# A change to a kernel

A Trainium2 kernel in Tile. Each change is traced through the code before it is run; then its result is given, and at the end why.

## The kernel

This version passes the check below.

~~~python
import heapq
import math
from contextlib import ExitStack
import concourse.bass as bass
import concourse.tile as tile
from concourse import mybir
from concourse.masks import make_identity
from concourse._compat import with_exitstack
F32 = mybir.dt.float32
AF = mybir.ActivationFunctionType
ALU = mybir.AluOpType
AX = mybir.AxisListType
MAXT = 0.9999899864196777
A = math.atanh(MAXT)
EPS = 1e-7
EPS2 = EPS * EPS
LN_EPS = 1e-6
SCL = 2.0**-16
RSCL = 2.0**-8
SMALL = 0.25
TANH_M = 7.90531110763549805**2
TANH_A = [
    -2.76076847742355e-16, 2.00018790482477e-13, -8.60467152213735e-11, 5.12229709037114e-08,
    1.48572235717979e-05, 6.37261928875436e-04, 4.89352455891786e-03,
]
TANH_B = [1.19825839466702e-06, 1.18534705686654e-04, 2.26843463243900e-03, 4.89352518554385e-03]
def _beta(a, b):
    return math.exp(math.lgamma(a) + math.lgamma(b) - math.lgamma(a + b))
class Buf:
    def __init__(self, ap, tag, bufs, space):
        self.ap, self.tag, self.bufs, self.space = ap, tag, bufs, space
        self.psum = space == "psum"
        self.log = []
        self.users = 0
        self.seq = None
class Op:
    __slots__ = ("ways", "eng", "fn", "occ", "key", "deps", "bufs", "n", "start", "end", "nbytes")
class Plan:
    def __init__(self, nc, tc):
        self.nc, self.tc = nc, tc
        self.ops, self.byname, self.tags = [], {}, {}
        self.key = 0
        self.open = None
    def tile(self, pool, shape, tag, name, bufs, dtype=F32, space="sbuf"):
        ap = pool.tile(shape, dtype, tag=tag, name=name, bufs=bufs)
        b = Buf(ap, tag, bufs, space)
        self.byname[ap.tensor.name] = b
        t = self.tags.setdefault(tag, [])
        b.seq = len(t)
        t.append(b)
        return ap
    def region(self, ap):
        b = self.byname.get(ap.tensor.name)
        if b is None:
            return None
        dims = ap.ap
        step = dims[0][0]
        off = int(ap.offset)
        full = b.ap.ap[0][0]
        p0, lo = divmod(off, full)
        hi = lo + 1 + sum(s * (n - 1) for s, n in dims[1:])
        if b.psum:
            lo, hi = lo // 512 * 512, (hi + 511) // 512 * 512
        return b, p0, p0 + dims[0][1], lo, hi
    def add(self, ways, ins, outs, reserve=(), nbytes=0):
        if self.open is not None:
            (eng, fn, occ, lat, _), = ways
            assert eng == self.open[0]
            self.open[1].append(fn)
            self.open[2] += occ
            self.open[3].extend(ins)
            self.open[4].extend(outs)
            self.open[5] = lat
            return
        op = Op()
        op.ways, op.eng, op.key, op.nbytes = ways, ways[0][0], (self.key, len(self.ops)), nbytes
        op.deps, op.bufs, op.n, op.fn = set(), [], len(self.ops), None
        seen = set()
        for ap, write in [(a, False) for a in ins] + [(a, True) for a in outs]:
            r = self.region(ap)
            if r is None:
                continue
            b, p0, p1, lo, hi = r
            if b.tag in ("ja", "jd"):
                continue
            for q0, q1, l, h, w, o in b.log:
                if o is not op and p0 < q1 and q0 < p1 and lo < h and l < hi:
                    if write or w or (b.psum and (len(ways) > 1 or len(o.ways) > 1 or o.eng != op.eng)):
                        op.deps.add(o)
            b.log.append((p0, p1, lo, hi, write, op))
            if id(b) not in seen:
                seen.add(id(b))
                op.bufs.append(b)
        for ap in reserve:
            b = self.byname[ap.tensor.name]
            if id(b) not in seen:
                seen.add(id(b))
                op.bufs.append(b)
        for b in op.bufs:
            b.users += 1
        self.ops.append(op)
    def group(self, eng, reserve=()):
        plan = self
        class G:
            def __enter__(self):
                plan.open = [eng, [], 0.0, [], [], 0.0]
            def __exit__(self, *a):
                e, fns, occ, ins, outs, lat = plan.open
                plan.open = None
                plan.add([(e, lambda: [f() for f in fns], occ, lat, False)], ins, outs, reserve)
        return G()
    def run(self):
        ops = self.ops
        users = {}
        waits = {}
        left = {}
        for o in ops:
            waits[o] = len(o.deps)
            for d in o.deps:
                users.setdefault(d, []).append(o)
        live = {t: 0 for t in self.tags}
        nxt = {t: 0 for t in self.tags}
        started = set()
        for t in self.tags.values():
            for b in t:
                left[b] = b.users
        engines = ["PE", "DVE", "ACT", "POOL", "SP"]
        ready = {e: [] for e in engines}
        free = {e: 0.0 for e in engines}
        held_by = {"DVE": 0.0, "POOL": 0.0}
        events = []
        seq = 0
        def offer(o):
            for w in o.ways:
                heapq.heappush(ready[w[0]], (o.key, o.n, o, w))
        for o in ops:
            if not waits[o]:
                offer(o)
        now, done, dma = 0.0, 0, 0.0
        order = []
        def room(o):
            for b in o.bufs:
                if b in started:
                    continue
                if b.psum or b.tag[0] == "j":
                    if live[b.tag] + sum(1 for c in o.bufs if c.tag == b.tag and c not in started) > b.bufs:
                        return False
                elif nxt[b.tag] != b.seq or live[b.tag] >= b.bufs:
                    return False
            return True
        while done < len(ops):
            progress = False
            for e in engines:
                if free[e] > now + 1e-9:
                    continue
                held, pick = [], None
                h = ready[e]
                other = {"DVE": "POOL", "POOL": "DVE"}.get(e)
                while h:
                    it = heapq.heappop(h)
                    if it[2].fn is not None:
                        continue
                    if not room(it[2]):
                        held.append(it)
                        continue
                    if e == "DVE" and it[3][4] and held_by[other] > now + 0.05:
                        if pick is None:
                            pick = it
                        else:
                            held.append(it)
                        if len(held) < 12:
                            continue
                        break
                    if pick is not None:
                        held.append(pick)
                    pick = it
                    break
                for it in held:
                    heapq.heappush(h, it)
                if pick is None:
                    continue
                o, (o.eng, o.fn, o.occ, lat, lock) = pick[2], pick[3]
                for b in o.bufs:
                    if b not in started:
                        started.add(b)
                        live[b.tag] += 1
                        nxt[b.tag] = max(nxt[b.tag], b.seq + 1)
                o.start = now
                if lock:
                    o.start = max(now, held_by[other])
                    held_by[e] = o.start + o.occ
                free[e] = o.start + o.occ
                if o.nbytes:
                    dma = max(dma, now + 2.0) + o.nbytes / 280e3
                    o.end = dma + 1.0
                else:
                    o.end = free[e] + lat
                order.append(o)
                seq += 1
                heapq.heappush(events, (o.end, seq, 0, o))
                heapq.heappush(events, (free[e], seq, 1, None))
                progress = True
            if progress:
                continue
            if not events:
                stuck = [(o.key, o.eng, [(b.ap.tensor.name, b in started, live[b.tag]) for b in o.bufs]) for e in engines for _, _, o, _ in ready[e][:2]]
                held = {t: [b.ap.tensor.name for b in bs if b in started and left[b]] for t, bs in self.tags.items()}
                held = {t: h for t, h in held.items() if len(h) >= self.tags[t][0].bufs and len(self.tags[t]) > self.tags[t][0].bufs}
                raise RuntimeError(f"no order: {done} of {len(ops)}; {stuck} {held}")
            now = events[0][0]
            while events and events[0][0] <= now + 1e-9:
                _, _, kind, o = heapq.heappop(events)
                if kind:
                    continue
                done += 1
                for u in users.get(o, ()):
                    waits[u] -= 1
                    if not waits[u]:
                        offer(u)
                for b in o.bufs:
                    left[b] -= 1
                    if not left[b]:
                        live[b.tag] -= 1
        self.span = max(o.end for o in ops)
        self.order = order
        return order
    def issue(self):
        with self.tc.manual_schedule():
            for o in self.order:
                o.fn()
    @staticmethod
    def _n(ap):
        n = 1
        for s in ap.shape[1:]:
            n *= s
        return n
    def _ps(self, *aps):
        return any(self.byname[a.tensor.name].psum for a in aps if a.tensor.name in self.byname)
    def _dve(self, fn, n, rate, ins, lock, more=0.0):
        return ("DVE", fn, 0.068 + n / rate + more, 0.115, lock and not self._ps(*ins))
    def _pool(self, fn, occ):
        return ("POOL", fn, occ, 0.11, True)
    def _act_way(self, fn, n, more=0.0):
        return ("ACT", fn, 0.095 + n / 1240.0 + more, 0.13, False)
    def ts(self, out, in0, s1, s2=None, op0=ALU.mult, op1=None, eng="DVE"):
        n = self._n(out)
        ptr = [s for s in (s1, s2) if not isinstance(s, (int, float, type(None)))]
        kw = {} if op1 is None else {"op1": op1}
        ways = []
        for e in eng.split("/"):
            if e == "DVE":
                rate = 960.0 if self._ps(in0, out) else 1330.0
                fn = lambda: self.nc.vector.tensor_scalar(out, in0, s1, s2, op0, **kw)
                ways.append(self._dve(fn, n, rate, [in0, out], True, 0.025 * len(ptr) * (n > 64)))
            elif e == "POOL":
                if op1 is None:
                    fn = lambda: self.nc.gpsimd.tensor_scalar(out, in0, s1, 1.0, op0, ALU.mult)
                else:
                    fn = lambda: self.nc.gpsimd.tensor_scalar(out, in0, s1, s2, op0, op1)
                ways.append(self._pool(fn, 0.16 + n / 700.0))
            else:
                assert op0 == ALU.mult and op1 in (None, ALU.add)
                if op1 is None:
                    fn2 = lambda: self.nc.scalar.activation(out, in0, AF.Copy, scale=s1)
                else:
                    fn2 = lambda: self.nc.scalar.activation(out, in0, AF.Identity, scale=s1, bias=s2)
                ways.append(self._act_way(fn2, n, 0.05 * len(ptr)))
        self.add(ways, [in0] + ptr, [out])
    def tt(self, out, a, b, op, eng="DVE"):
        n = self._n(out)
        ways = []
        for e in eng.split("/"):
            if e == "DVE":
                fn = lambda: self.nc.vector.tensor_tensor(out, a, b, op)
                ways.append(self._dve(fn, n, 960.0, [a, b], True))
            else:
                fn2 = lambda: self.nc.gpsimd.tensor_tensor(out, a, b, op)
                ways.append(self._pool(fn2, 0.1 + n / 465.0))
        self.add(ways, [a, b], [out])
    def stt(self, out, a, s, b, op0, op1, accum=None):
        n = self._n(out)
        ptr = [] if isinstance(s, (int, float)) else [s]
        fn = lambda: self.nc.vector.scalar_tensor_tensor(
            out, a, s, b, op0, op1, **({} if accum is None else {"accum_out": accum})
        )
        more = 0.05 * len(ptr) * (n > 64) + (0.0 if accum is None else 0.07)
        self.add(
            [self._dve(fn, n, 960.0, [a, b], True, more)], [a, b] + ptr, [out] + ([] if accum is None else [accum])
        )
    def recip(self, out, a):
        n = self._n(out)
        self.add([self._dve(lambda: self.nc.vector.reciprocal(out, a), n, 150.0, [a], False)], [a], [out])
    def reduce(self, out, a):
        fn = lambda: self.nc.vector.tensor_reduce(out, a, AX.X, ALU.add)
        self.add([self._dve(fn, self._n(a), 960.0, [a], False)], [a], [out])
    def copy(self, out, a, eng="DVE"):
        n = self._n(out)
        ways = []
        for e in eng.split("/"):
            if e == "DVE":
                rate = 960.0 if self._ps(a) else 1330.0
                ways.append(self._dve(lambda: self.nc.vector.tensor_copy(out, a), n, rate, [a], True))
            else:
                ways.append(self._act_way(lambda: self.nc.scalar.activation(out, a, AF.Copy), n))
        self.add(ways, [a], [out])
    def bn(self, out, a):
        self.add([self._dve(lambda: self.nc.vector.bn_stats(out, a), self._n(a), 960.0, [a], False)], [a], [out])
    def act(self, out, a, func, scale=1.0, bias=None, accum=None):
        n = self._n(out)
        ptr = [s for s in (scale, bias) if s is not None and not isinstance(s, (int, float))]
        kw = {}
        if bias is not None:
            kw["bias"] = bias
        if accum is not None:
            kw["accum_out"] = accum
        fn = lambda: self.nc.scalar.activation(out, a, func, scale=scale, **kw)
        more = 0.04 * len(ptr) + (0.093 if accum is not None else 0.0)
        self.add([self._act_way(fn, n, more)], [a] + ptr, [out] + ([] if accum is None else [accum]))
    def mm(self, out, lhsT, rhs, start, stop):
        n, k = self._n(rhs), lhsT.shape[0]
        occ = 2 * max(n / 1200.0 + 0.002, 0.11) if k == 128 else 0.066 if k == 64 else 0.041
        fn = lambda: self.nc.tensor.matmul(out, lhsT=lhsT, rhs=rhs, start=start, stop=stop)
        self.add([("PE", fn, occ, 0.2, False)], [lhsT, rhs], [out])
    def tr(self, out, a, ident):
        self.add([("PE", lambda: self.nc.tensor.transpose(out, a, ident), 0.12, 0.2, False)], [a, ident], [out])
    def dma(self, out, in_, nbytes, after=None):
        fn = lambda: self.nc.sync.dma_start(out=out, in_=in_)
        self.add([("SP", fn, 0.5, 0.0, False)], [in_], [out], nbytes=nbytes)
        if after is not None:
            self.ops[-1].deps.add(after)
        return self.ops[-1]
@with_exitstack
def kernel_body(
    ctx: ExitStack,
    tc: tile.TileContext,
    x: bass.AP,
    cond: bass.AP,
    w_q: bass.AP,
    b_q: bass.AP,
    w_k: bass.AP,
    b_k: bass.AP,
    w_v: bass.AP,
    b_v: bass.AP,
    w_o: bass.AP,
    b_o: bass.AP,
    w_f1: bass.AP,
    b_f1: bass.AP,
    w_f2: bass.AP,
    b_f2: bass.AP,
    w_ada: bass.AP,
    b_ada: bass.AP,
    out: bass.AP,
):
    nc = tc.nc
    P = 128
    B, S, D = x.shape
    H = 16
    HD = D // H
    FF = w_f1.shape[1]
    NJ = FF // P
    NT = B * S // P
    G = 4
    NG = NT // G
    R = _beta(HD / 2, 0.5) / _beta(D / 2, 0.5)
    assert S == 64 and D == 256 and NT % G == 0 and G % 4 == 0
    assert math.sqrt(H) / R < 1.0
    const = ctx.enter_context(tc.tile_pool(name="const", bufs=1))
    wk = ctx.enter_context(tc.tile_pool(name="wk", bufs=2))
    sm = ctx.enter_context(tc.tile_pool(name="sm", bufs=2))
    dr = ctx.enter_context(tc.tile_pool(name="dr", bufs=1, space=bass.MemoryType.DRAM))
    ps = ctx.enter_context(tc.tile_pool(name="ps", bufs=4, space=bass.MemoryType.PSUM))
    pl = Plan(nc, tc)
    def T(shape, tag, name, bufs=2):
        return pl.tile(wk, shape, tag, name, bufs)
    def C(shape, name):
        return pl.tile(const, shape, name, name, 1)
    def small(shape, tag, bufs=2):
        return pl.tile(sm, shape, tag, tag, bufs)
    def bank(name):
        return pl.tile(ps, [P, 512], "bank", name, 4, space="psum")
    def dbl(name):
        return pl.tile(ps, [P, 1024], "dbl", name, 2, space="psum")
    nc.scalar.preload_act_table_set("natural_log_exp_and_others")
    ident = C([P, P], "ident")
    make_identity(nc, ident)
    ones = C([P, 1], "ones")
    nc.vector.memset(ones, 1.0)
    par = C([P, 2], "par")
    nc.vector.tensor_reduce(
        par, ident.rearrange("p (g e s) -> p e g s", e=2, s=HD), AX.XY, ALU.add
    )
    ves = [C([P, 2, H, HD + 1], f"ve{k}") for k in range(2)]
    for v in ves:
        nc.vector.memset(v, R)
    x_t = x.rearrange("(i a) s d -> (a s) i d", a=2)
    out_t = out.rearrange("(i a) s d -> (a s) i d", a=2)
    KB = 1024
    xs = {}
    def load_x(g):
        t = T([P, G, D], "x", f"x{g}", 2)
        for h in range(G // 4):
            i0 = g * G + 4 * h
            pl.dma(t[:, 4 * h : 4 * h + 4, :], x_t[:, i0 : i0 + 4, :], 512 * KB, wrote if g else None)
        xs[g] = t
    def rsqrt_core(o, ss, tag, room=0):
        shape = list(ss.shape)
        room = [P, max(shape[1], room)] if len(shape) == 2 else shape
        e = small(room, tag + "e", 2)[:, : shape[1]]
        pl.act(e, ss, AF.Ln)
        pl.act(e, e, AF.Exp, scale=-0.5)
        t = small(room, tag + "t", 2)[:, : shape[1]]
        pl.tt(t, e, ss, ALU.mult)
        pl.stt(t, t, -0.5, e, ALU.mult, ALU.mult)
        pl.stt(o, t, 1.5, e, ALU.add, ALU.mult)
    def rsqrt_scaled(ss, tag):
        shape = list(ss.shape)
        m = small(shape, tag + "m", 2)
        pl.ts(m, ss, EPS2, SCL, ALU.max, ALU.mult)
        o = small(shape, tag + "o", 2)
        rsqrt_core(o, m, tag)
        return o
    def clip_factor(o, ss, tag):
        r = rsqrt_scaled(ss, tag)
        pl.ts(o, r, A * RSCL, 1.0, ALU.mult, ALU.min)
    def norm_scalars(st, tag, n, s, o, vv, room=0):
        def sc(k, bufs=1):
            return small([P, max(n, room)], tag + k, bufs)[:, :n]
        sm_, df, sv = sc("sm"), sc("df"), sc("sv")
        pl.tt(sm_, st[:, :, 1], st[:, :, 4], ALU.add)
        pl.tt(df, st[:, :, 1], st[:, :, 4], ALU.subtract)
        pl.tt(sv, st[:, :, 2], st[:, :, 5], ALU.add)
        s2 = sc("s2")
        pl.tt(s2, sm_, sm_, ALU.mult)
        pl.tt(df, df, df, ALU.mult)
        pl.stt(sv, df, D / 4.0, sv, ALU.mult, ALU.add)
        pl.stt(vv, s2, D / 4.0, sv, ALU.mult, ALU.add)
        m, rn = sc("m"), sc("rn")
        pl.ts(m, vv, EPS2, SCL, ALU.max, ALU.mult)
        rsqrt_core(rn, m, tag + "rn", room)
        nn, l1, l2, c, mm_, z = sc("nn"), sc("l1"), sc("l2"), sc("c"), sc("mm"), sc("z")
        pl.stt(nn, m, RSCL / SCL, rn, ALU.mult, ALU.mult)
        pl.ts(mm_, m, 1.0 / SCL, SMALL * SMALL, ALU.mult, ALU.min)
        pl.ts(nn, nn, MAXT, None, ALU.min)
        pl.ts(z, mm_, 1.0 / 11, None, ALU.mult)
        pl.act(l1, nn, AF.Ln, scale=1.0, bias=ones)
        pl.act(l2, nn, AF.Ln, scale=-1.0, bias=ones)
        for k in range(4, 0, -1):
            pl.stt(z, z, 1.0 / (2 * k + 1), mm_, ALU.add, ALU.mult)
        pl.tt(l1, l1, l2, ALU.subtract)
        pl.stt(l1, l1, 0.5 * RSCL, rn, ALU.mult, ALU.mult)
        pl.stt(z, z, 1.0, l1, ALU.add, ALU.subtract)
        pl.stt(z, nn, SMALL, z, ALU.is_lt, ALU.mult)
        pl.tt(c, z, l1, ALU.add)
        q, rq = sc("q"), sc("rq")
        pl.tt(q, c, c, ALU.mult)
        pl.stt(q, q, 1.0 / D, sv, ALU.mult, ALU.mult)
        pl.ts(q, q, LN_EPS, None, ALU.add)
        rsqrt_core(rq, q, tag + "rq", room)
        pl.tt(s, c, rq, ALU.mult)
        pl.stt(o, sm_, -0.5, s, ALU.mult, ALU.mult)
    def mobius_scalars(x2, wp, xpd, tag):
        def sc(k, bufs=1):
            return small([P, G], tag + k, bufs)
        p2 = wp[:, 1, :]
        r = rsqrt_scaled(wp, tag + "r")
        f, m = sc("f"), sc("m")
        pl.ts(f, r[:, 0, :], A * RSCL, 1.0, ALU.mult, ALU.min)
        pl.tt(m, f, f, ALU.mult)
        pl.tt(m, m, p2, ALU.mult)
        pl.ts(m, m, TANH_M, None, ALU.min)
        a_, b_ = TANH_A, TANH_B
        k, d = sc("k"), sc("d")
        pl.stt(k, m, a_[1] / a_[0], m, ALU.add, ALU.mult)
        pl.stt(d, m, b_[1] / b_[0], m, ALU.add, ALU.mult)
        for c in a_[2:6]:
            pl.stt(k, k, c / a_[0], m, ALU.add, ALU.mult)
        pl.stt(d, d, b_[2] / b_[0], m, ALU.add, ALU.mult)
        pl.ts(d, d, b_[3] / b_[0], b_[0] / a_[0], ALU.add, ALU.mult)
        rd = sc("rd")
        pl.recip(rd, d)
        pl.stt(k, k, a_[6] / a_[0], rd, ALU.add, ALU.mult)
        pl.tt(k, k, f, ALU.mult)
        pl.stt(k, r[:, 1, :], RSCL, k, ALU.mult, ALU.min)
        y2, xy = sc("y2"), sc("xy")
        pl.tt(y2, k, k, ALU.mult)
        pl.tt(y2, y2, p2, ALU.mult)
        pl.tt(xy, k, xpd, ALU.mult)
        t1, den = sc("t1"), sc("den")
        pl.stt(t1, xy, 2.0, y2, ALU.mult, ALU.add)
        pl.tt(den, x2, y2, ALU.mult)
        pl.stt(den, xy, 2.0, den, ALU.mult, ALU.add)
        pl.ts(den, den, 1.0, EPS, ALU.add, ALU.max)
        rq = sc("rq")
        pl.recip(rq, den)
        a, b = sc("a", 2), sc("b", 2)
        pl.stt(a, t1, 1.0, rq, ALU.add, ALU.mult)
        pl.stt(b, x2, 1.0, k, ALU.subtract, ALU.mult)
        pl.stt(b, b, -1.0, rq, ALU.mult, ALU.mult)
        return a, b
    cond_sb = T([P, D], "z", "cond_sb", 2)
    pl.dma(cond_sb, cond, 128 * KB)
    wada = [T([P, 6 * D], "u", f"wada{c}", 2) for c in range(2)]
    for k in range(2):
        for c in range(2):
            cols = slice(0, 512) if k == 0 else slice(512, 6 * D)
            pl.dma(wada[c][:, cols], w_ada[c * P : (c + 1) * P, cols], (256 + 256 * k) * KB)
        if k == 0:
            load_x(0)
            bada = []
            for n in range(3):
                t = T([P, 512], "hT", f"bada{n}", NJ + 1)
                pl.dma(t, b_ada[n * 512 : (n + 1) * 512].partition_broadcast(P), 256 * KB)
                bada.append(t)
    wqkv = C([P, 2, 3 * D], "wqkv")
    bqkv = C([P, 3 * D], "bqkv")
    wo = C([P, 2, D], "wo")
    bo = C([P, D], "bo")
    w1 = C([P, 2, FF], "w1")
    b1 = C([P, NJ], "b1")
    w2 = C([P, NJ, D], "w2")
    b2 = C([P, D], "b2")
    condT = T([P, 2, B], "kT", "condT", 2)
    cps = bank("cps")
    with pl.group("PE"):
        for c in range(2):
            pl.tr(cps[:, c * B : (c + 1) * B], cond_sb[:, c * P : (c + 1) * P], ident)
    pl.copy(condT.rearrange("p c b -> p (c b)"), cps[:, : 2 * B])
    ada = T([P, 6 * D], "pt", "ada", 1)
    ada_d = pl.tile(dr, [B, 6 * D], "ada_d", "ada_d", 1)
    for n in range(3):
        aps = bank(f"aps{n}")
        with pl.group("PE"):
            for c in range(2):
                pl.mm(aps, condT[:, c, :], wada[c][:, n * 512 : (n + 1) * 512], c == 0, c == 1)
        for h in range(2):
            k = 2 * n + h
            part = slice(h * D, (h + 1) * D)
            one = 1.0 if k in (1, 4) else 0.0
            pl.stt(ada[:, k * D : (k + 1) * D], aps[:, part], one, bada[n][:, part], ALU.add, ALU.add)
        wrote = pl.dma(ada_d[:, n * 512 : (n + 1) * 512], ada[:, n * 512 : (n + 1) * 512], 256 * KB)
        if n == 0:
            first = wrote
            for k, (w, b) in enumerate(((w_q, b_q), (w_k, b_k), (w_v, b_v))):
                pl.dma(wqkv[:, :, k * D : (k + 1) * D], w.rearrange("(c p) f -> p c f", p=P), 256 * KB, first)
                pl.dma(bqkv[:, k * D : (k + 1) * D], b.partition_broadcast(P), 128 * KB, first)
    pl.dma(wo, w_o.rearrange("(c p) f -> p c f", p=P), 256 * KB, wrote)
    pl.dma(bo, b_o.partition_broadcast(P), 128 * KB, wrote)
    pl.dma(b1, b_f1.rearrange("(j p) -> p j", p=P), 4 * KB, wrote)
    pl.dma(b2, b_f2.partition_broadcast(P), 128 * KB, wrote)
    def load_w1():
        pl.dma(w1, w_f1.rearrange("(c p) f -> p c f", p=P), 1024 * KB, wrote)
    def load_w2():
        pl.dma(w2, w_f2.rearrange("(j p) f -> p j f", p=P), 1024 * KB, wrote)
    def rows(dst, i0, n, k0, nk):
        for a in range(2):
            src = bass.AP(
                ada_d.tensor, ada_d.offset + (2 * i0 + a) * 6 * D + k0 * D,
                [[0, S], [2 * 6 * D, n], [1, nk * D]],
            )
            pl.dma(dst[a * S : (a + 1) * S], src, S * n * nk * D * 4)
    def modulated(src, l0, i0, s, o, k0, tag):
        y = T([P, 4, D], "y" + tag[0], f"y{tag}", 1)
        nss = small([P, 4], "nss" + tag[0])
        for t in range(4):
            pl.ts(y[:, t, :], src[:, l0 + t, :], s[:, t : t + 1], o[:, t : t + 1], ALU.mult, ALU.add, eng="ACT/DVE")
        for h in range(2):
            hs_ = slice(2 * h, 2 * h + 2)
            md = T([P, 2, 2 * D], "md" + tag[0], f"md{tag}{h}", 2)
            rows(md, i0 + 2 * h, 2, k0, 2)
            pl.tt(y[:, hs_, :], y[:, hs_, :], md[:, :, D : 2 * D], ALU.mult)
            pl.tt(y[:, hs_, :], y[:, hs_, :], md[:, :, 0:D], ALU.add, eng="POOL")
        for t in range(4):
            j = T([P, D], "ja", f"jy{tag}{t}", 1)
            pl.act(j, y[:, t, :], AF.Square, accum=nss[:, t : t + 1])
        f = small([P, 4], "fy" + tag[0])
        clip_factor(f, nss, "cf" + tag[0])
        return y, f
    def transposed(y, tag):
        yT = T([P, 2, 512], "yT" + tag[0], f"yT{tag}", 2)
        tp = dbl(f"tp{tag}")
        with pl.group("PE", [yT]):
            for c in range(2):
                for t in range(4):
                    pl.tr(tp[:, c * 512 + t * P : c * 512 + (t + 1) * P], y[:, t, c * P : (c + 1) * P], ident)
        pl.act(yT.rearrange("p c s -> p (c s)"), tp, AF.Copy)
        return yT
    def gated(w, gt, p, x_row, w2c, p2c, xpc, tag):
        pl.tt(p, w, gt, ALU.mult)
        for t in range(2):
            j1 = T([P, D], "ja", f"j1{tag}{t}", 1)
            pl.act(j1, w[:, t, :], AF.Square, accum=w2c[:, t : t + 1])
            j2 = T([P, D], "ja", f"j2{tag}{t}", 1)
            pl.act(j2, p[:, t, :], AF.Square, accum=p2c[:, t : t + 1])
            j3 = T([P, D], "jd", f"j3{tag}{t}", 1)
            pl.stt(j3, x_row[:, t, :], 1.0, p[:, t, :], ALU.mult, ALU.mult, accum=xpc[:, t : t + 1])
    def attention_pair(l, i0, t0, yT, fy, x_g, x1, wp, xpd):
        tag = f"a{i0}"
        u = T([P, 2, 3 * D], "u", f"u{tag}", 2)
        for t in range(2):
            qk = dbl(f"qkv{tag}{t}")
            cols = slice((t0 + t) * P, (t0 + t + 1) * P)
            with pl.group("PE", [u]):
                for n0, n1_ in ((0, 512), (512, 768)):
                    for c in range(2):
                        pl.mm(qk[:, n0:n1_], yT[:, c, cols], wqkv[:, c, n0:n1_], c == 0, c == 1)
            pl.stt(u[:, t, :], qk[:, 0 : 3 * D], fy[:, t0 + t : t0 + t + 1], bqkv, ALU.mult, ALU.add)
        hs = small([P, 6, H + 1], "hs")
        for t in range(2):
            usq = T([P, 3, D], "usq", f"usq{tag}{t}", 1)
            pl.act(usq.rearrange("p a d -> p (a d)"), u[:, t, :], AF.Square)
            pl.reduce(hs[:, 3 * t : 3 * t + 3, 0:H], usq.rearrange("p a (h e) -> p a h e", e=HD))
        pl.reduce(hs[:, :, H : H + 1], hs[:, :, 0:H])
        r = rsqrt_scaled(hs.rearrange("p a h -> p (a h)"), "rh").rearrange("p (a h) -> p a h", h=H + 1)
        lim = small([P, 6, 1], "lim")
        pl.ts(lim, r[:, :, H : H + 1], R * A * RSCL, R, ALU.mult, ALU.min)
        g = small([P, 6, H], "g")
        pl.stt(g, r[:, :, 0:H], A * RSCL, lim.to_broadcast([P, 6, H]), ALU.mult, ALU.min)
        ve = ves[(i0 // 2) % 2]
        for t in range(2):
            uq = u[:, t, 0:512].rearrange("p (a e) -> p a e", e=HD)
            gq = g[:, 3 * t : 3 * t + 2, :].rearrange("p a h -> p (a h)")
            pl.tt(uq, uq, gq.unsqueeze(2).to_broadcast([P, 2 * H, HD]), ALU.mult, eng="POOL")
        for t in range(2):
            pl.tt(
                ve[:, t, :, 0:HD], u[:, t, 512:768].rearrange("p (h e) -> p h e", e=HD),
                g[:, 3 * t + 2, :].unsqueeze(2).to_broadcast([P, H, HD]), ALU.mult,
            )
        kT = T([P, 2, 2, P], "kT", f"kT{tag}", 2)
        qx = T([P, 2, 2, 2, P], "qx", f"qx{tag}", 1)
        tq = dbl(f"tq{tag}")
        tq5 = tq.rearrange("p (a t f s) -> p a t f s", a=2, t=2, f=2)
        with pl.group("PE", [kT, qx]):
            for a in range(2):
                for t in range(2):
                    for f in range(2):
                        c0 = a * 256 + f * P
                        pl.tr(tq5[:, a, t, f, :], u[:, t, c0 : c0 + P], ident)
        for e in range(2):
            pl.act(
                qx.rearrange("p t f e s -> p (t f) e s")[:, :, e, :],
                tq5[:, 0].rearrange("p t f s -> p (t f) s"), AF.Copy, scale=par[:, e : e + 1],
            )
        pl.copy(kT.rearrange("p t f s -> p (t f s)"), tq[:, 512:1024], eng="DVE/ACT")
        pt = T([P, 4, 2, 2, 2, S], "pt", f"pt{tag}", 1)
        sc = [dbl(f"sc{tag}{k}").rearrange("p (r t f n) -> p r t f n", r=2, t=2, f=2) for k in range(2)]
        with pl.group("PE", [pt]):
            for t in range(2):
                for f in range(2):
                    for b in range(2):
                        for rg in range(4):
                            rows_ = slice(32 * rg, 32 * rg + 32)
                            toks = slice(S * b, S * b + S)
                            pl.mm(sc[rg // 2][toks, rg % 2, t, f], kT[rows_, t, f, toks], qx[rows_, t, f, :, toks], True, True)
        for k in range(2):
            pl.act(
                pt[:, 2 * k : 2 * k + 2].rearrange("p r t f e s -> p (r t f e s)"),
                sc[k].rearrange("p r t f n -> p (r t f n)"), AF.Exp, scale=1.0 / math.sqrt(HD),
            )
        z = T([P, 2, 2, 8, HD], "z", f"z{tag}", 2)
        av = dbl(f"av{tag}")
        avh = av.rearrange("p (b x) -> p b x", b=2)[:, :, : 16 * (HD + 1)].rearrange("p b (t h e) -> p b t h e", t=2, h=8)
        with pl.group("PE", [z]):
            for t in range(2):
                for h in range(8):
                    rg, e = h // 2, h % 2
                    for f in range(2):
                        for b in range(2):
                            toks = slice(S * b, S * b + S)
                            f_ = f ^ b
                            pl.mm(
                                avh[S * f_ : S * f_ + S, b, t, h, :], pt[toks, rg, t, f_, e, :], ve[toks, t, 8 * f_ + h, :],
                                True, True,
                            )
        rd = small([P, 2, 2, 8, 1], "rd")
        for b in range(2):
            pl.recip(rd[:, b], avh[:, b, :, :, HD : HD + 1])
            pl.tt(z[:, :, b], avh[:, b, :, :, 0:HD], rd[:, b].to_broadcast([P, 2, 8, HD]), ALU.mult)
        zT = T([P, 2, 2, 2, S], "zT", f"zT{tag}", 1)
        tz = bank(f"tz{tag}").rearrange("p (x f s) -> p x f s", x=4, f=2)
        zf = z.rearrange("p t b h d -> p (t b) (h d)")
        with pl.group("PE", [zT]):
            for k in range(4):
                pl.tr(tz[:, k].rearrange("p f s -> p (f s)"), zf[:, k, :], ident)
        for f in range(2):
            pl.copy(zT[:, f].rearrange("p t b s -> p (t b) s"), tz[:, :, f, :], eng="ACT/DVE")
        zTf = zT.rearrange("p c t b s -> p c (t b s)")
        w = T([P, 2, D], "w", f"w{tag}", 2)
        gt = T([P, 2, D], "ga", f"ga{tag}", 2)
        rows(gt, i0, 2, 2, 1)
        wps = bank(f"wp{tag}")
        with pl.group("PE", [w]):
            for t in range(2):
                for c in range(2):
                    pl.mm(wps[:, t * D : (t + 1) * D], zTf[:, c, t * P : (t + 1) * P], wo[:, c, :], c == 0, c == 1)
        pl.tt(w, wps.rearrange("p (t d) -> p t d", t=2), bo.unsqueeze(1).to_broadcast([P, 2, D]), ALU.add)
        gated(
            w, gt, x1[:, l : l + 2, :], x_g[:, l : l + 2, :], wp[:, 0, l : l + 2], wp[:, 1, l : l + 2],
            xpd[:, l : l + 2], tag,
        )
    def attention(g):
        x_g = xs[g]
        s, o, x2 = (t[:, g * G : (g + 1) * G] for t in (s_all, o_all, x2_all))
        x1 = T([P, G, D], "x1", f"x1_{g}", 3)
        wp, xpd = small([P, 2, G], "wpa"), small([P, G], "xpa")
        for qd in range(G // 4):
            i0 = g * G + 4 * qd
            tag = f"a{i0}"
            y, fy = modulated(x_g, 4 * qd, i0, s[:, 4 * qd : 4 * qd + 4], o[:, 4 * qd : 4 * qd + 4], 0, tag)
            yT = transposed(y, tag)
            for pr in range(2):
                attention_pair(4 * qd + 2 * pr, i0 + 2 * pr, 2 * pr, yT, fy, x_g, x1, wp, xpd)
        a, b = mobius_scalars(x2, wp, xpd, "ma")
        for i in range(G):
            ax = T([P, D], "jx", f"ax{g}_{i}", 2)
            pl.ts(ax, x_g[:, i, :], a[:, i : i + 1], None, ALU.mult, eng="ACT/POOL")
            pl.stt(x1[:, i, :], x1[:, i, :], b[:, i : i + 1], ax, ALU.mult, ALU.add)
        return x1
    def mlp(g, x1):
        st = small([P, G, 6], "n2st")
        for i in range(G):
            pl.bn(st[:, i, :], x1[:, i, :])
        s, o, x2 = small([P, G], "n2s"), small([P, G], "n2o"), small([P, G], "n2vv", 3)
        norm_scalars(st, "n2", G, s, o, x2)
        p2 = T([P, G, D], "p2", f"p2_{g}", 2)
        wp, xpd = small([P, 2, G], "wpm"), small([P, G], "xpm")
        for qd in range(G // 4):
            l0 = 4 * qd
            i0 = g * G + l0
            tag = f"m{i0}"
            y, fy = modulated(x1, l0, i0, s[:, l0 : l0 + 4], o[:, l0 : l0 + 4], 3, tag)
            for t in range(4):
                pl.ts(y[:, t, :], y[:, t, :], fy[:, t : t + 1], None, ALU.mult, eng="ACT/DVE")
            yT = transposed(y, tag)
            hT = []
            hacc = [T([P, 512], "hacc", f"hacc{tag}{k}", 2) for k in range(2)]
            for j in range(NJ):
                hj = T([P, 512], "hT", f"hT{tag}{j}", NJ + 1)
                hp = bank(f"hp{tag}{j}")
                with pl.group("PE", [hj]):
                    for c in range(2):
                        pl.mm(hp, w1[:, c, j * P : (j + 1) * P], yT[:, c, :], c == 0, c == 1)
                pl.act(hj, hp, AF.Identity, bias=b1[:, j : j + 1])
                hT.append(hj)
                if j % (NJ // 2) == 0:
                    hq = T([P, NJ // 2, 512], "hq", f"hq{tag}{j}", 1)
                pl.act(hq[:, j % (NJ // 2), :], hj, AF.Square)
                if j % (NJ // 2) == NJ // 2 - 1:
                    pl.reduce(hacc[j // (NJ // 2)], hq.rearrange("p j s -> p s j"))
            pl.tt(hacc[0], hacc[0], hacc[1], ALU.add, eng="DVE/POOL")
            hn = bank(f"hn{tag}")
            with pl.group("PE"):
                for t in range(4):
                    pl.mm(hn[:, t : t + 1], hacc[0][:, t * P : (t + 1) * P], ones, True, True)
            fh = small([P, 4], "fh")
            clip_factor(fh, hn[:, 0:4], "ch")
            for k in range(2):
                f = T([P, 2, D], "f", f"f{tag}{k}", 2)
                gt = T([P, 2, D], "gm", f"gm{tag}{k}", 2)
                rows(gt, i0 + 2 * k, 2, 5, 1)
                fp = bank(f"fp{tag}{k}")
                for t in range(2):
                    tt_ = 2 * k + t
                    with pl.group("PE", [f]):
                        for j in range(NJ):
                            pl.mm(fp[:, t * D : (t + 1) * D], hT[j][:, tt_ * P : (tt_ + 1) * P], w2[:, j, :], j == 0, j == NJ - 1)
                for t in range(2):
                    tt_ = 2 * k + t
                    pl.stt(f[:, t, :], fp[:, t * D : (t + 1) * D], fh[:, tt_ : tt_ + 1], b2, ALU.mult, ALU.add)
                l = l0 + 2 * k
                gated(
                    f, gt, p2[:, l : l + 2, :], x1[:, l : l + 2, :], wp[:, 0, l : l + 2], wp[:, 1, l : l + 2],
                    xpd[:, l : l + 2], f"{tag}{k}",
                )
        a, b = mobius_scalars(x2, wp, xpd, "mm")
        for i in range(G):
            if i % 2 == 0:
                xr = T([P, 2, D], "xr", f"xr{g}_{i}", 2)
                pl.dma(xr, x_t[:, g * G + i : g * G + i + 2, :], 256 * KB, wrote)
            bx = T([P, D], "jx", f"bx{g}_{i}", 2)
            pl.stt(bx, x1[:, i, :], a[:, i : i + 1], xr[:, i % 2, :], ALU.mult, ALU.add)
            pl.stt(p2[:, i, :], p2[:, i, :], b[:, i : i + 1], bx, ALU.mult, ALU.add)
            if i % 4 == 3:
                i0 = g * G + i - 3
                pl.dma(out_t[:, i0 : i0 + 4, :], p2[:, i - 3 : i + 1, :], 512 * KB)
    s_all, o_all, x2_all = C([P, NT], "s_all"), C([P, NT], "o_all"), C([P, NT], "x2_all")
    def statistics(i0, i1, tile_of):
        st = T([P, 512], "hacc", f"n1st{i0}", 2)[:, : 6 * (i1 - i0)].rearrange("p (i k) -> p i k", k=6)
        for i in range(i0, i1):
            pl.bn(st[:, i - i0, :], tile_of(i))
        norm_scalars(st, "n1", i1 - i0, *(t[:, i0:i1] for t in (s_all, o_all, x2_all)), NT - 4 * G)
    def passing(i):
        if i % 2 == 0:
            t = passing.t = T([P, 2, D], "hT", f"xp{i}", NJ + 1)
            pl.dma(t, x_t[:, i : i + 2, :], 256 * KB, wrote)
        return passing.t[:, i % 2, :]
    LAG = 2.5
    for g in range(NG):
        pl.key = g
        if g == 0:
            statistics(0, G, lambda i: xs[0][:, i, :])
            load_w1()
            load_w2()
        else:
            load_x(g)
        x1 = attention(g)
        if g == 0:
            pl.key = 0.5
            statistics(G, 4 * G, passing)
            statistics(4 * G, NT, passing)
        pl.key = g + LAG
        mlp(g, x1)
    pl.run()
    pl.issue()
    kernel_body.plan = pl
_INS = ["x", "cond_1024"] + [
    "L0_cond_" + n
    for n in (
        "w_q b_q w_k b_k w_v b_v w_o b_o w_f1 b_f1 w_f2 b_f2 w_ada b_ada".split()
    )
]
def kernel(**inputs):
    import numpy as _np
    import concourse.bacc as _bacc
    import concourse.tile as _tile
    from concourse import mybir as _mybir
    from concourse.bass_utils import run_bass_kernel_spmd as _run
    nc = _bacc.Bacc("TRN2", target_bir_lowering=False, num_devices=1)
    arrays, args = {}, []
    for name in _INS:
        a = _np.ascontiguousarray(inputs[name])
        arrays[f"in_{name}_dram"] = a
        args.append(
            nc.dram_tensor(
                f"in_{name}_dram", a.shape, _mybir.dt.from_np(a.dtype), kind="ExternalInput"
            ).ap()
        )
    shape = tuple(inputs["x"].shape)
    args.append(nc.dram_tensor("out_0_dram", shape, _mybir.dt.float32, kind="ExternalOutput").ap())
    with _tile.TileContext(nc) as tc:
        kernel_body(tc, *args)
    r = _run(nc, [arrays], core_ids=[0])
    return r.results[0]["out_0_dram"]
~~~

## The check

Each version is built for the chip and then run in the instruction-level simulator with its race detector on. The run must end, and the outputs must be finite and agree with the reference within bounds. A version can fail by a data race, a semaphore race, a deadlock, NaN or inf, wrong values, a read of memory that it has not written, or a refusal by the build. The simulator fills memory that was never written with NaN and refuses most reads of bytes that still belong to an earlier tile. Tile gives a tile its slot at its first write; tiles of one tag take their slots in the order in which the code first writes them, while other ready work may be reordered; a deadlock over slots is found when the kernel is built.

## Change 1, to the kernel above

~~~diff
--- before.py
+++ after.py
@@ -191,8 +191,8 @@
                     held_by[e] = o.start + o.occ
                 free[e] = o.start + o.occ
                 if o.nbytes:
-                    dma = max(dma, now + 2.0) + o.nbytes / 280e3
-                    o.end = dma + 1.0
+                    dma = max(dma, now + 2.2) + o.nbytes / 250e3
+                    o.end = dma + 0.3
                 else:
                     o.end = free[e] + lat
                 order.append(o)
@@ -318,11 +318,16 @@
         self.add([self._act_way(fn, n, more)], [a] + ptr, [out] + ([] if accum is None else [accum]))
     def mm(self, out, lhsT, rhs, start, stop):
         n, k = self._n(rhs), lhsT.shape[0]
-        occ = 2 * max(n / 1200.0 + 0.002, 0.11) if k == 128 else 0.066 if k == 64 else 0.041
+        occ = 2 * max(n / 1200.0 + 0.002, 0.11) if k == 128 else 0.03
+        if k == 128 and self._n(lhsT) == 32:
+            occ = 0.25
         fn = lambda: self.nc.tensor.matmul(out, lhsT=lhsT, rhs=rhs, start=start, stop=stop)
         self.add([("PE", fn, occ, 0.2, False)], [lhsT, rhs], [out])
     def tr(self, out, a, ident):
         self.add([("PE", lambda: self.nc.tensor.transpose(out, a, ident), 0.12, 0.2, False)], [a, ident], [out])
+    def dmas(self, pairs, nbytes):
+        fn = lambda: [self.nc.sync.dma_start(out=o, in_=i) for o, i in pairs]
+        self.add([("SP", fn, 0.5 * len(pairs), 0.0, False)], [i for _, i in pairs], [o for o, _ in pairs], nbytes=nbytes)
     def dma(self, out, in_, nbytes, after=None):
         fn = lambda: self.nc.sync.dma_start(out=out, in_=in_)
         self.add([("SP", fn, 0.5, 0.0, False)], [in_], [out], nbytes=nbytes)
@@ -385,6 +390,9 @@
     make_identity(nc, ident)
     ones = C([P, 1], "ones")
     nc.vector.memset(ones, 1.0)
+    ones32, mean32 = C([P, 32], "ones32"), C([P, 1], "mean32")
+    nc.vector.memset(ones32, 1.0)
+    nc.vector.memset(mean32, 1.0 / 32)
     par = C([P, 2], "par")
     nc.vector.tensor_reduce(
         par, ident.rearrange("p (g e s) -> p e g s", e=2, s=HD), AX.XY, ALU.add
@@ -400,7 +408,7 @@
         t = T([P, G, D], "x", f"x{g}", 2)
         for h in range(G // 4):
             i0 = g * G + 4 * h
-            pl.dma(t[:, 4 * h : 4 * h + 4, :], x_t[:, i0 : i0 + 4, :], 512 * KB, wrote if g else None)
+            pl.dma(t[:, 4 * h : 4 * h + 4, :], x_t[:, i0 : i0 + 4, :], 512 * KB, rows.last if g else None)
         xs[g] = t
     def rsqrt_core(o, ss, tag, room=0):
         shape = list(ss.shape)
@@ -497,20 +505,18 @@
         pl.stt(b, x2, 1.0, k, ALU.subtract, ALU.mult)
         pl.stt(b, b, -1.0, rq, ALU.mult, ALU.mult)
         return a, b
-    cond_sb = T([P, D], "z", "cond_sb", 2)
+    cond_sb = T([P, D], "z", "cond_sb", 1)
     pl.dma(cond_sb, cond, 128 * KB)
-    wada = [T([P, 6 * D], "u", f"wada{c}", 2) for c in range(2)]
-    for k in range(2):
-        for c in range(2):
-            cols = slice(0, 512) if k == 0 else slice(512, 6 * D)
-            pl.dma(wada[c][:, cols], w_ada[c * P : (c + 1) * P, cols], (256 + 256 * k) * KB)
-        if k == 0:
-            load_x(0)
-            bada = []
-            for n in range(3):
-                t = T([P, 512], "hT", f"bada{n}", NJ + 1)
-                pl.dma(t, b_ada[n * 512 : (n + 1) * 512].partition_broadcast(P), 256 * KB)
-                bada.append(t)
+    wada, bada, ada, behind = [], [], [], []
+    for n, w in ((0, 512), (1, 1024)):
+        wada.append([T([P, w], "yTm" if n else "hT", f"wada{n}{c}", 2 if n else NJ + 1) for c in range(2)])
+    for n in range(3):
+        bada.append(T([P, 512], "hT", f"bada{n}", NJ + 1))
+        ada.append(T([P, 512], "hT", f"ada{n}", NJ + 1))
+    for c in range(2):
+        pl.dma(wada[0][c], w_ada[c * P : (c + 1) * P, 0:512], 256 * KB)
+    load_x(0)
+    pl.dma(bada[0], b_ada[0:512].partition_broadcast(P), 256 * KB)
     wqkv = C([P, 2, 3 * D], "wqkv")
     bqkv = C([P, 3 * D], "bqkv")
     wo = C([P, 2, D], "wo")
@@ -519,45 +525,58 @@
     b1 = C([P, NJ], "b1")
     w2 = C([P, NJ, D], "w2")
     b2 = C([P, D], "b2")
-    condT = T([P, 2, B], "kT", "condT", 2)
+    cols = [slice(k * D, (k + 1) * D) for k in range(3)]
+    pl.dmas([(wqkv[:, :, c], w.rearrange("(c p) f -> p c f", p=P)) for c, w in zip(cols, (w_q, w_k, w_v))], 768 * KB)
+    pl.dmas([(bqkv[:, c], b.partition_broadcast(P)) for c, b in zip(cols, (b_q, b_k, b_v))], 384 * KB)
+    for c in range(2):
+        behind.append(pl.dma(wada[1][c], w_ada[c * P : (c + 1) * P, 512 : 6 * D], 512 * KB))
+    for n in (1, 2):
+        behind.append(pl.dma(bada[n], b_ada[n * 512 : (n + 1) * 512].partition_broadcast(P), 256 * KB))
+    condT = T([P, 2, B], "kT", "condT", 1)
     cps = bank("cps")
     with pl.group("PE"):
         for c in range(2):
             pl.tr(cps[:, c * B : (c + 1) * B], cond_sb[:, c * P : (c + 1) * P], ident)
     pl.copy(condT.rearrange("p c b -> p (c b)"), cps[:, : 2 * B])
-    ada = T([P, 6 * D], "pt", "ada", 1)
-    ada_d = pl.tile(dr, [B, 6 * D], "ada_d", "ada_d", 1)
+    parts = {}
+    for k0, nk in ((0, 2), (2, 1), (3, 2), (5, 1)):
+        parts[k0] = pl.tile(dr, [B, nk * D], f"ada_d{k0}", f"ada_d{k0}", 1)
     for n in range(3):
         aps = bank(f"aps{n}")
         with pl.group("PE"):
             for c in range(2):
-                pl.mm(aps, condT[:, c, :], wada[c][:, n * 512 : (n + 1) * 512], c == 0, c == 1)
+                w = wada[0][c] if n == 0 else wada[1][c][:, (n - 1) * 512 : n * 512]
+                pl.mm(aps, condT[:, c, :], w, c == 0, c == 1)
         for h in range(2):
             k = 2 * n + h
             part = slice(h * D, (h + 1) * D)
             one = 1.0 if k in (1, 4) else 0.0
-            pl.stt(ada[:, k * D : (k + 1) * D], aps[:, part], one, bada[n][:, part], ALU.add, ALU.add)
-        wrote = pl.dma(ada_d[:, n * 512 : (n + 1) * 512], ada[:, n * 512 : (n + 1) * 512], 256 * KB)
-        if n == 0:
-            first = wrote
-            for k, (w, b) in enumerate(((w_q, b_q), (w_k, b_k), (w_v, b_v))):
-                pl.dma(wqkv[:, :, k * D : (k + 1) * D], w.rearrange("(c p) f -> p c f", p=P), 256 * KB, first)
-                pl.dma(bqkv[:, k * D : (k + 1) * D], b.partition_broadcast(P), 128 * KB, first)
-    pl.dma(wo, w_o.rearrange("(c p) f -> p c f", p=P), 256 * KB, wrote)
-    pl.dma(bo, b_o.partition_broadcast(P), 128 * KB, wrote)
-    pl.dma(b1, b_f1.rearrange("(j p) -> p j", p=P), 4 * KB, wrote)
-    pl.dma(b2, b_f2.partition_broadcast(P), 128 * KB, wrote)
-    def load_w1():
+            pl.stt(ada[n][:, part], aps[:, part], one, bada[n][:, part], ALU.add, ALU.add)
+            if k in (1, 2, 4, 5):
+                k0 = k - 1 if k in (1, 4) else k
+                lo = max(0, k0 - 2 * n) * D
+                if k in (1, 2, 5):
+                    wrote = pl.dma(parts[k0], ada[n][:, lo : (h + 1) * D], (k - k0 + 1) * 128 * KB)
+                else:
+                    pl.dma(parts[3][:, 0:D], ada[1][:, D : 2 * D], 128 * KB)
+                    pl.dma(parts[3][:, D : 2 * D], ada[2][:, 0:D], 128 * KB)
+    def load_rest():
+        pl.dma(wo, w_o.rearrange("(c p) f -> p c f", p=P), 256 * KB, wrote)
+        pl.dma(bo, b_o.partition_broadcast(P), 128 * KB, wrote)
         pl.dma(w1, w_f1.rearrange("(c p) f -> p c f", p=P), 1024 * KB, wrote)
-    def load_w2():
+        pl.dma(b1, b_f1.rearrange("(j p) -> p j", p=P), 4 * KB, wrote)
         pl.dma(w2, w_f2.rearrange("(j p) f -> p j f", p=P), 1024 * KB, wrote)
+        pl.dma(b2, b_f2.partition_broadcast(P), 128 * KB, wrote)
     def rows(dst, i0, n, k0, nk):
         for a in range(2):
-            src = bass.AP(
-                ada_d.tensor, ada_d.offset + (2 * i0 + a) * 6 * D + k0 * D,
-                [[0, S], [2 * 6 * D, n], [1, nk * D]],
-            )
-            pl.dma(dst[a * S : (a + 1) * S], src, S * n * nk * D * 4)
+            part = parts[k0]
+            src = bass.AP(part.tensor, part.offset + (2 * i0 + a) * nk * D, [[0, S], [2 * nk * D, n], [1, nk * D]])
+            op = pl.dma(dst[a * S : (a + 1) * S], src, S * n * nk * D * 4)
+            if i0 == 2 and a == 1 and rows.last is None:
+                rows.last = op
+                for o in behind:
+                    o.deps.add(op)
+    rows.last = None
     def modulated(src, l0, i0, s, o, k0, tag):
         y = T([P, 4, D], "y" + tag[0], f"y{tag}", 1)
         nss = small([P, 4], "nss" + tag[0])
@@ -568,7 +587,7 @@
             md = T([P, 2, 2 * D], "md" + tag[0], f"md{tag}{h}", 2)
             rows(md, i0 + 2 * h, 2, k0, 2)
             pl.tt(y[:, hs_, :], y[:, hs_, :], md[:, :, D : 2 * D], ALU.mult)
-            pl.tt(y[:, hs_, :], y[:, hs_, :], md[:, :, 0:D], ALU.add, eng="POOL")
+            pl.tt(y[:, hs_, :], y[:, hs_, :], md[:, :, 0:D], ALU.add, eng="DVE/POOL" if i0 < G else "POOL")
         for t in range(4):
             j = T([P, D], "ja", f"jy{tag}{t}", 1)
             pl.act(j, y[:, t, :], AF.Square, accum=nss[:, t : t + 1])
@@ -625,7 +644,7 @@
                 ve[:, t, :, 0:HD], u[:, t, 512:768].rearrange("p (h e) -> p h e", e=HD),
                 g[:, 3 * t + 2, :].unsqueeze(2).to_broadcast([P, H, HD]), ALU.mult,
             )
-        kT = T([P, 2, 2, P], "kT", f"kT{tag}", 2)
+        kT = T([P, 2, 2, P], "kT", f"kT{tag}", 1)
         qx = T([P, 2, 2, 2, P], "qx", f"qx{tag}", 1)
         tq = dbl(f"tq{tag}")
         tq5 = tq.rearrange("p (a t f s) -> p a t f s", a=2, t=2, f=2)
@@ -656,7 +675,7 @@
                 pt[:, 2 * k : 2 * k + 2].rearrange("p r t f e s -> p (r t f e s)"),
                 sc[k].rearrange("p r t f n -> p (r t f n)"), AF.Exp, scale=1.0 / math.sqrt(HD),
             )
-        z = T([P, 2, 2, 8, HD], "z", f"z{tag}", 2)
+        z = T([P, 2, 2, 8, HD], "z", f"z{tag}", 1)
         av = dbl(f"av{tag}")
         avh = av.rearrange("p (b x) -> p b x", b=2)[:, :, : 16 * (HD + 1)].rearrange("p b (t h e) -> p b t h e", t=2, h=8)
         with pl.group("PE", [z]):
@@ -732,7 +751,8 @@
                 pl.ts(y[:, t, :], y[:, t, :], fy[:, t : t + 1], None, ALU.mult, eng="ACT/DVE")
             yT = transposed(y, tag)
             hT = []
-            hacc = [T([P, 512], "hacc", f"hacc{tag}{k}", 2) for k in range(2)]
+            hsum = bank(f"hsum{tag}")
+            hq = []
             for j in range(NJ):
                 hj = T([P, 512], "hT", f"hT{tag}{j}", NJ + 1)
                 hp = bank(f"hp{tag}{j}")
@@ -741,16 +761,19 @@
                         pl.mm(hp, w1[:, c, j * P : (j + 1) * P], yT[:, c, :], c == 0, c == 1)
                 pl.act(hj, hp, AF.Identity, bias=b1[:, j : j + 1])
                 hT.append(hj)
-                if j % (NJ // 2) == 0:
-                    hq = T([P, NJ // 2, 512], "hq", f"hq{tag}{j}", 1)
-                pl.act(hq[:, j % (NJ // 2), :], hj, AF.Square)
-                if j % (NJ // 2) == NJ // 2 - 1:
-                    pl.reduce(hacc[j // (NJ // 2)], hq.rearrange("p j s -> p s j"))
-            pl.tt(hacc[0], hacc[0], hacc[1], ALU.add, eng="DVE/POOL")
+                q = T([P, 512], "hq", f"hq{tag}{j}", 5)
+                pl.act(q, hj, AF.Square)
+                hq.append(q)
+                if j % 4 == 3:
+                    with pl.group("PE"):
+                        for k in range(4):
+                            pl.mm(hsum[32 * k : 32 * k + 32, :], ones32, hq[j - 3 + k], j == 3, j == NJ - 1)
+            hacc = T([P, 512], "hacc", f"hacc{tag}", 1)
+            pl.copy(hacc, hsum, eng="DVE/ACT")
             hn = bank(f"hn{tag}")
             with pl.group("PE"):
                 for t in range(4):
-                    pl.mm(hn[:, t : t + 1], hacc[0][:, t * P : (t + 1) * P], ones, True, True)
+                    pl.mm(hn[:, t : t + 1], hacc[:, t * P : (t + 1) * P], mean32, True, True)
             fh = small([P, 4], "fh")
             clip_factor(fh, hn[:, 0:4], "ch")
             for k in range(2):
@@ -775,7 +798,7 @@
         for i in range(G):
             if i % 2 == 0:
                 xr = T([P, 2, D], "xr", f"xr{g}_{i}", 2)
-                pl.dma(xr, x_t[:, g * G + i : g * G + i + 2, :], 256 * KB, wrote)
+                pl.dma(xr, x_t[:, g * G + i : g * G + i + 2, :], 256 * KB, rows.last)
             bx = T([P, D], "jx", f"bx{g}_{i}", 2)
             pl.stt(bx, x1[:, i, :], a[:, i : i + 1], xr[:, i % 2, :], ALU.mult, ALU.add)
             pl.stt(p2[:, i, :], p2[:, i, :], b[:, i : i + 1], bx, ALU.mult, ALU.add)
@@ -783,30 +806,30 @@
                 i0 = g * G + i - 3
                 pl.dma(out_t[:, i0 : i0 + 4, :], p2[:, i - 3 : i + 1, :], 512 * KB)
     s_all, o_all, x2_all = C([P, NT], "s_all"), C([P, NT], "o_all"), C([P, NT], "x2_all")
+    BATCH = 6 * G
     def statistics(i0, i1, tile_of):
-        st = T([P, 512], "hacc", f"n1st{i0}", 2)[:, : 6 * (i1 - i0)].rearrange("p (i k) -> p i k", k=6)
+        st = small([P, BATCH, 6], "n1st", 1)[:, : i1 - i0, :]
         for i in range(i0, i1):
             pl.bn(st[:, i - i0, :], tile_of(i))
-        norm_scalars(st, "n1", i1 - i0, *(t[:, i0:i1] for t in (s_all, o_all, x2_all)), NT - 4 * G)
+        norm_scalars(st, "n1", i1 - i0, *(t[:, i0:i1] for t in (s_all, o_all, x2_all)), BATCH)
     def passing(i):
         if i % 2 == 0:
-            t = passing.t = T([P, 2, D], "hT", f"xp{i}", NJ + 1)
-            pl.dma(t, x_t[:, i : i + 2, :], 256 * KB, wrote)
+            t = passing.t = T([P, 2, D], "xp", f"xp{i}", 2)
+            pl.dma(t, x_t[:, i : i + 2, :], 256 * KB, rows.last)
         return passing.t[:, i % 2, :]
-    LAG = 2.5
+    LAG = 3
+    batches = {0: (1, 2), 1: (2, 5), 3: (5, 10), 8: (10, 16)}
     for g in range(NG):
         pl.key = g
         if g == 0:
             statistics(0, G, lambda i: xs[0][:, i, :])
-            load_w1()
-            load_w2()
+            load_rest()
         else:
             load_x(g)
         x1 = attention(g)
-        if g == 0:
-            pl.key = 0.5
-            statistics(G, 4 * G, passing)
-            statistics(4 * G, NT, passing)
+        if g in batches:
+            pl.key = g + 0.5
+            statistics(batches[g][0] * G, batches[g][1] * G, passing)
         pl.key = g + LAG
         mlp(g, x1)
     pl.run()
~~~

### Trace

1. Hunks, in order.
- `run`, `mm`: cost constants of the planner. They alter issue order and, for an op with several `ways`, which engine takes it.
- `dmas`: several `dma_start` in one planner op.
- New constants `ones32` [128,32] and `mean32` [128,1].
- `load_x`, `xr`, `passing`: the added dependency becomes `rows.last`.
- Prologue: `cond_sb`/`z` and `condT`/`kT` drop to 1 buffer. `wada`, `ada` move to tags `hT` and `yTm`. `ada_d` splits into four DRAM `parts`. `load_rest` is new.
- `rows`: reads `parts[k0]`, sets `rows.last`, gates `behind`.
- `modulated`: the add may go to DVE for `i0 < G`.
- `mlp`: squares are summed by matmuls into bank `hsum`. `hq` gets 5 buffers, `hacc` 1.
- `statistics`: tag `n1st`, `BATCH`, tag `xp`, four batches, `LAG = 3`.

2. Shapes. `cond_sb` is [128,256], so B = 128, NT = 64, NG = 16. `w1` is 1024 KB over 256 rows, so FF = 1024 and NJ = 8. `batches` ends at 16 = NG, which agrees.

3. Are all columns of `parts` written, with the right data?
- k=1 (n=0, h=1): k0=0, lo=0, `ada[0][:, 0:512]` goes to `parts[0]` [128,512].
- k=2 (n=1, h=0): k0=2, lo=0, `ada[1][:, 0:256]` goes to `parts[2]`.
- k=4 (n=2, h=0): the else branch writes `ada[1][:, 256:512]` (chunk 3) and `ada[2][:, 0:256]` (chunk 4) into `parts[3]`.
- k=5: lo=(5−4)·256=256, `ada[2][:, 256:512]` goes to `parts[5]`.
Each source was written by an `stt` earlier in the code. For n=2, `wada[1][c][:, 512:1024]` holds `w_ada` columns 1024:1536, as needed. Callers use (k0,nk) = (0,2), (3,2), (2,1), (5,1), which are exactly the keys.

4. `rows` addresses. For nk=2 the row pitch is 512. With i0=0, a=1 it reads rows 1 and 3. With i0=62, a=1 it reads rows 125 and 127, ending at element 128·512, the end of the tile. In `region`, `full` = nk·D, lo=0 and hi covers every column, and partitions p0..p0+64 overlap the writes over 0..128. The read is therefore issued after each writer of that part.

5. Is `rows.last` set before use, and does it close a cycle? It is set in `attention(0)`, `modulated` h=1 (i0=2, a=1). `load_x(0)` evaluates `rows.last if g else None` with g=0, so `rows` is not touched before it exists. `load_x(1)`, `passing` and `xr` are traced after `attention(0)`. That DMA needs `parts[0]`, which needs `aps0`, `wada[0]`, `bada[0]` and `condT`, none of them in `behind`. `waits` is counted in `run`, after the edges are added. The graph stays acyclic.

6. Tag order in the prologue. `room` demands `nxt[b.tag] == b.seq`. The `hT` sequence is wada00, wada01, bada0, ada0, bada1, ada1, bada2, ada2: eight tiles in nine slots. `bada2` starts only after `ada1` starts, which needs `aps1` and `bada1`, both free once `rows.last` ends. A blocked SP op goes to `held`, so others pass it. `wada[1][c]` is 4096 B, equal to `yTm` [2,512] fp32, and both copies are released at `aps2`, ahead of the first MLP `yT`.

7. Does the single `kT` slot block? `condT` holds it until the `aps2` matmuls. Those need `wada[1]` and a bank, not `kT`. The `tq` group reserves `[kT, qx]`, so it takes no `dbl` slot while waiting. `cond_sb` frees `z` after the two `cps` transposes, and the `av` group reserves `[z]` the same way. Every `T(...)` of these tags now says 1.

8. The `hsum` matmuls. At j=3, k=0..3 write `hsum[0:32]`, `[32:64]`, `[64:96]`, `[96:128]` from `hq[0..3]` with start set. At j=7 they add `hq[4..7]` with stop set. Does the start of k=1 clear the bits of k=0? The Trainium skill, "PSUM — Partial Sum Buffer", states that the clear covers the bank only on the quadrants the matmul writes, and that groups in different quadrants are independent. It also allows different column tiles in one bank. So the j=7 matmuls accumulate. All four use the same 128 rows, so no row tiles collide.

9. Legality. Each output is 512 fp32 columns, one bank. The Trainium skill, "TensorE: Matmul & The Clock Gate", gives column positions 0/32/64/96 taken from the output's start partition and reports a measured 4×4 packing. It also carries a remark on a quadrant-3 fault in the bus-select table. The position 96 is thus listed as legal, with some residual doubt about the builder.

10. Value. Quadrant k holds Σ_p(hq[k]+hq[4+k]), repeated on 32 partitions. `pl.copy(hacc, hsum)` reads all 128×512 elements, all written. `hn[:, t]` = Σ over 128 partitions × 1/32 = the sum over all eight j, the quantity the old reduce and `ones` gave. 1/32 is exact. `ones32` and `mean32` are memset before any planned op is issued.

11. Slots in the MLP. `hq` 0..3 stay live until the j=3 group, `hq4` takes the fifth slot, and 5..7 follow the release. Can four banks all be stuck? `fp0(g)` and `fp1(g)` can wait for `fh`, and `hsum(g+1)` can wait for `hacc(g)`, which waits for a bank for `hn(g)`. That is three. `hsum(g+2)` needs `hT(g+1)` slots that only `fp(g+1)` frees, and both `f` slots are taken. `hp`, `tz` and `wps` reserve their SBUF targets and drain. The fourth bank reaches `hn(g)`.

12. Statistics. Group 0 is computed at g=0. Group 1 follows `attention(0)`, groups 2–4 follow `attention(1)`, 5–9 follow `attention(3)`, 10–15 follow `attention(8)`. Each column of `s_all` is written before its reader is traced. The widest batch is 24 = `BATCH`. `xp` pairs start at even i (4, 8, 20, 40) and the last reads tiles 62:64, within bounds.

13. Space, as a difference per partition: `z` −2048, `kT` −2048, `hacc` −2048, `hq` 8192→10240 is +2048, `xp` +4096; `u`, `pt`, `hT`, `yTm` keep their sizes. That nets 0. `n1st` adds 576 and the constants about 160, while 22 `n1` slots shrink from 192 to 96 B, −2112. The total falls. PSUM tags are unchanged.

14. `dmas` writes disjoint column ranges of `wqkv` and `bqkv`, all listed in `outs`. The DVE option for the add has SBUF operands starting at partition 0. Removed `first` edges ordered only bandwidth; data waits come from Tile.

15. Weighing. No fault was followed to a failure. The riskiest new access is the four-quadrant accumulation in `hsum`, closed by the 32-aligned slices `hsum[32 * k : 32 * k + 32, :]` with start only at `j == 3`. A refusal of the output at partition 96 is the remaining possibility. The version is expected to pass.

Verdict before the run: it passes the check (chance of passing: 84 in 100).

### Result

The version passed the check. It also gave the right result on a Trainium2 chip.

## Why change 1 passed

A near version read memory that it had not written, or went out of bounds:

~~~text
RuntimeError: Attempt to read data for sbuf tensor wo_98 (id: 24) accessed memory that's uninitialized
~~~

From that version to this one (the hunks that bear on the fault; 5 others are left out):

~~~diff
--- before.py
+++ after.py
@@ -549,16 +552,20 @@
             part = slice(h * D, (h + 1) * D)
             one = 1.0 if k in (1, 4) else 0.0
-            pl.stt(ada[:, k * D : (k + 1) * D], aps[:, part], one, bada[n][:, part], ALU.add, ALU.add)
+            pl.stt(ada[n][:, part], aps[:, part], one, bada[n][:, part], ALU.add, ALU.add)
             if k in (1, 2, 4, 5):
                 k0 = k - 1 if k in (1, 4) else k
-                part = parts[k0]
-                pl.dma(part, ada[:, k0 * D : (k + 1) * D], (k - k0 + 1) * 128 * KB)
+                lo = max(0, k0 - 2 * n) * D
+                if k in (1, 2, 5):
+                    wrote = pl.dma(parts[k0], ada[n][:, lo : (h + 1) * D], (k - k0 + 1) * 128 * KB)
+                else:
+                    pl.dma(parts[3][:, 0:D], ada[1][:, D : 2 * D], 128 * KB)
+                    pl.dma(parts[3][:, D : 2 * D], ada[2][:, 0:D], 128 * KB)
     def load_rest():
-        pl.dma(wo, w_o.rearrange("(c p) f -> p c f", p=P), 256 * KB, rows.last)
-        pl.dma(bo, b_o.partition_broadcast(P), 128 * KB, rows.last)
-        pl.dma(w1, w_f1.rearrange("(c p) f -> p c f", p=P), 1024 * KB, rows.last)
-        pl.dma(b1, b_f1.rearrange("(j p) -> p j", p=P), 4 * KB, rows.last)
-        pl.dma(w2, w_f2.rearrange("(j p) f -> p j f", p=P), 1024 * KB, rows.last)
-        pl.dma(b2, b_f2.partition_broadcast(P), 128 * KB, rows.last)
+        pl.dma(wo, w_o.rearrange("(c p) f -> p c f", p=P), 256 * KB, wrote)
+        pl.dma(bo, b_o.partition_broadcast(P), 128 * KB, wrote)
+        pl.dma(w1, w_f1.rearrange("(c p) f -> p c f", p=P), 1024 * KB, wrote)
+        pl.dma(b1, b_f1.rearrange("(j p) -> p j", p=P), 4 * KB, wrote)
+        pl.dma(w2, w_f2.rearrange("(j p) f -> p j f", p=P), 1024 * KB, wrote)
+        pl.dma(b2, b_f2.partition_broadcast(P), 128 * KB, wrote)
     def rows(dst, i0, n, k0, nk):
         for a in range(2):
@@ -817,9 +824,8 @@
         if g == 0:
             statistics(0, G, lambda i: xs[0][:, i, :])
+            load_rest()
         else:
             load_x(g)
         x1 = attention(g)
-        if g == 0:
-            load_rest()
         if g in batches:
             pl.key = g + 0.5
~~~

The fragile place is where `load_rest()` is called. The deciding rule comes from the code: `Plan.add` links an op only to entries already in `b.log`, so a buffer's writer must be traced before its first reader. `issue` then emits in the planned order.

This version calls `load_rest()` under `if g == 0:` ahead of `x1 = attention(g)`. The DMAs into `wo` and `bo` are logged first, and the `wps` matmuls on `wo[:, c, :]` depend on them. The original kernel was protected the same way, with these DMAs in the prologue.

The near version gated the loads on `rows.last`, which is set only inside `attention(0)`, and called `load_rest()` after it. The `wps` groups of both pairs of group 0 found no writer of `wo` in the log. Through `if write or w`, the later DMA was made to wait for those reads instead. This fits the message on `wo_98` being uninitialized. The reader is not named but is likely the first `wps` matmul, the only line that reads `wo`. `bo` was misordered likewise; `w1`, `b1`, `w2`, `b2` still preceded `mlp(0, x1)`.

The new gate `wrote`, the `parts[5]` DMA, needs `aps2`, `wada[1]` and `rows.last`, none of which needs `wo`, so no cycle forms.

The trace in hindsight. Steps 3 to 8 and 12 carried the forecast, and the sums of step 13 recount (net 0; 22 × 96 = 2112). The trace missed the place where the near version broke: step 1 notes "`load_rest` is new" and no step checks that it precedes the first read of `wo`, or that the `wrote` gate is acyclic. Step 14's "data waits come from Tile" leaves out that `Plan` must first issue the writer. Step 2 inferred B, FF and NJ from tile shapes and byte counts, since the input shapes are not printed. The build and the chip run settle step 9's doubt about output partition 96.

To carry over. In a kernel whose own planner derives dependencies from trace order, when a constant load is moved into a helper or given a new gate, check that the call is traced before the first op that reads each tile it fills, and that the gate does not depend on that reader.
